# A change to a kernel

A Trainium2 kernel in raw Bass. Each change is traced through the code before it is run; then its result is given, and at the end why.

## The inputs

From the reference program:

~~~python
kernel_name = 'mk_flamingo_gated_d4_seqx_r8_67a261'
~~~

The reference program's inputs, by name, type and shape:

~~~text
x: float32 [8, 128, 128]
ctx_1024: float32 [8, 128, 128]
fside_BxSxS2_0: float32 [8, 128, 128]
mask_BxSxS2_ik1: int32 [8, 128, 128]
g_xattn: float32 [4]
g_ffn: float32 [4]
L0_xattn_igate_w: float32 [8, 384]
L0_xattn_igate_b: float32 [8]
L0_xattn_fgate_w: float32 [8, 384]
L0_xattn_fgate_b: float32 [8]
L0_xattn_ln_scale: float32 [128]
L0_ffn_Wr: float32 [8, 128]
L0_ffn_br: float32 [8]
L0_ffn_W1: float32 [8, 512, 128]
L0_ffn_b1: float32 [8, 512]
L0_ffn_W2: float32 [8, 128, 512]
L0_ffn_b2: float32 [8, 128]
L1_xattn_wq_w: float32 [128, 128]
L1_xattn_wq_b: float32 [128]
L1_xattn_wk_w: float32 [128, 128]
L1_xattn_wk_b: float32 [128]
L1_xattn_wv_w: float32 [128, 128]
L1_xattn_wv_b: float32 [128]
L1_xattn_dense_w: float32 [128, 128]
L1_xattn_dense_b: float32 [128]
L1_ffn_packed_weight: int32 [4096]
L1_ffn_weight_scale: float32 [1]
L1_ffn_bias: float32 [128]
L2_xattn_wq_k: float32 [128, 128]
L2_xattn_wq_b: float32 [128]
L2_xattn_wk_k: float32 [128, 128]
L2_xattn_wk_b: float32 [128]
L2_xattn_wv_k: float32 [128, 128]
L2_xattn_wv_b: float32 [128]
L2_xattn_wo_k: float32 [128, 128]
L2_xattn_wo_b: float32 [128]
L2_ffn_gate_w: float32 [64, 128]
L2_ffn_w_gate: float32 [64, 96, 128]
L2_ffn_w_up: float32 [64, 96, 128]
L2_ffn_w_down: float32 [64, 128, 96]
L3_xattn_wq: float32 [128, 128]
L3_xattn_wk: float32 [128, 128]
L3_xattn_wv: float32 [128, 128]
L3_xattn_wo: float32 [128, 128]
L3_xattn_rel_bias: float32 [32, 16]
L3_ffn_router_w: float32 [128, 8]
L3_ffn_gate_w: float32 [8, 128, 128]
L3_ffn_up_w: float32 [8, 128, 128]
L3_ffn_down_w: float32 [8, 128, 128]
L3_ffn_shared_gate_w: float32 [128, 256]
L3_ffn_shared_up_w: float32 [128, 256]
L3_ffn_shared_down_w: float32 [256, 128]
~~~

## The kernel

This version passes the check below. Parts that the changes do not touch are left out, as marked.

~~~python
from contextlib import ExitStack
import numpy as np
import concourse.bass as bass
from concourse import mybir
NB, S, D = 8, 128, 128
TOK = NB * S
HALF = TOK // 2
F0, E0 = 512, 8
F2, E2, K2 = 96, 64, 8
F3, E3 = 128, 8
H0, DH0 = 8, 16
NH, DH = 16, 8
# ... lines 13 to 30 left out
def gated_mix_program(nc, t, out):
    fp32, fp16, bf16 = mybir.dt.float32, mybir.dt.float16, mybir.dt.bfloat16
    i32, u32 = mybir.dt.int32, mybir.dt.uint32
    ALU, ACT, AX = mybir.AluOpType, mybir.ActivationFunctionType, mybir.AxisListType.X
    ctx = ExitStack()
    with ctx:
# ... lines 37 to 39 left out
        def sem(name):
            if name not in sems:
                sems[name] = ctx.enter_context(nc.semaphore(name))
            return sems[name]
# ... lines 44 to 49 left out
        X = sb("X", [128, NB, D])
        XN = sb("XN", [128, NB, D])
        XH, XL = sb("XH", [128, NB, S], fp16), sb("XL", [128, NB, S], fp16)
# ... lines 53 to 59 left out
        EYE, EYEH = sb("EYE", [128, 128]), sb("EYEH", [128, 128], fp16)
# ... lines 61 to 69 left out
        MV = sb("MV", [128, NB, 2])
        EPS = sb("EPS", [128, 1])
        VE, RSTD = sb("VE", [128, NB]), sb("RSTD", [128, NB])
# ... lines 73 to 78 left out
        CW = sb("CW", [128, NB, 128], fp16)
        CT = sb("CT", [128, TOK], fp16)
        WRH, WRL = sb("WRH", [128, 8, 128], fp16), sb("WRL", [128, 8, 128], fp16)
        BQK, LOB = sb("BQK", [128, 3, 2, 4]), sb("LOB", [128, 3, 2, 4])
        LOM = sb("LOM", [128, 2])
        V32 = sb("V32", [128, NB, NH, 32])
        ONE8 = sb("ONE8", [128, 4, 32])
        MB = sb("MB", [128, 2, 4, 128], fp16)
        MF = sb("MF", [128, 3, NH])
        QX = sb("QX", [128, 2, 4, S], fp16)
        REC = sb("REC", [128, 128])
        AT = sb("AT", [128, 2, S])
        ATH, ATL = sb("ATH", [128, 2, S], fp16), sb("ATL", [128, 2, S], fp16)
# ... lines 92 to 99 left out
        def bank(i, n=1):
            return PS[:, 512 * i:512 * (i + n)]
# ... lines 102 to 105 left out
        PF, PG = (piece(at, 2048).rearrange("p (g n) -> p g n", g=4) for at in (0, 2048))
        TLO = piece(6144, 2048, fp16).rearrange("p (e n) -> p e n", e=4)
        KU, QU = (piece(at, 4 * TOK, fp16).rearrange("p (g b s) -> p g b s", g=4, b=NB) for at in (8192, 10240))
        TBF = (piece(2048, 2048), piece(4096, 2048))
        TBH, TBL = (piece(at, 4096, fp16).rearrange("p (i n) -> p i n", i=2) for at in (12288, 14336))
# ... lines 111 to 132 left out
        SG, TG, HF = (piece(at, 1024).rearrange("p (i n) -> p i n", i=2) for at in (1024, 2048, 3072))
# ... lines 134 to 136 left out
        WT = sb("WT", [128, 128], fp16)
# ... lines 138 to 140 left out
        XQ, XQT = (piece(at, NB * D, fp16).rearrange("p (b d) -> p b d", b=NB) for at in (4096, 5120))
        def products(pe, dst, pairs, start=True, stop=True):
            for i, (l, r) in enumerate(pairs):
                last = pe.matmul(dst, l, r, start=start and i == 0, stop=stop and i == len(pairs) - 1)
            return last
        def settled(eng, name):
            eng.sem_inc(sem("settled_" + name), 1)
# ... lines 148 to 150 left out
        def sp_loads(sp):
            for name, dst, src in (
                ("x", X[:], t["x"]), ("eye", EYE[:], t["eye"]), ("wsmall", WF[:], t["wsmall"]), ("ctxt", CF[:], t["ctxt"]),
                ("gb", GB[:], t["gb"]), ("bqk", BQK[:], t["bqk"]), ("lom", LOM[:], t["lom"]), ("ctok", CTOK, t["ctok"]), ("ar", AR[:], t["ar"]), ("al", AL[:], t["al"]),
                ("ndel", NDEL[:], t["ndel"]), ("caus", CAUS[:], t["caus"]), ("jm2", JM2[:], t["jm2"]),
                ("brow", BF[:], t["brow"]), ("one8", ONE8[:], t["one8"]),
            ):
                sp.dma_start(dst, src).then_inc(sem("ld_" + name), 16)
        def act_loads(act):
            for name, dst, src in (
# ... lines 161 to 164 left out
            ):
                act.dma_start(dst[:], src).then_inc(sem("ld_" + name), 16)
# ... lines 167 to 183 left out
        def split(dve, hi, lo, src, k):
            dve.tensor_copy(hi, src).then_inc(sem("split"), 1)
            dve.wait_ge(sem("split"), 2 * k + 1)
            dve.tensor_tensor(lo, src, hi, ALU.subtract).then_inc(sem("split"), 1)
        def dve_weights(dve):
# ... lines 189 to 191 left out
            for a in range(2):
                wq = WF[:, W_ATT[a]:W_ATT[a] + 128]
                dve.tensor_scalar(wq, wq, DH ** -0.5, None, ALU.mult).then_inc(sem("scaled"), 1)
                dve.tensor_scalar(BQK[:, a, 0, :], BQK[:, a, 0, :], DH ** -0.5, None, ALU.mult).then_inc(sem("scaled"), 1)
            dve.wait_ge(sem("scaled"), 4)
            for i in range(2):
                dve.tensor_scalar(LOB[:, :, i, :], BQK[:, :, i, :], LOM[:, i:i + 1], None, ALU.mult).then_inc(sem("lob"), 1)
# ... lines 199 to 201 left out
            threefold(dve, 0)
# ... lines 203 to 213 left out
        def dve_consts(dve):
            dve.wait_ge(sem("ld_eye"), 16)
            dve.tensor_copy(EYEH[:], EYE[:]).then_inc(sem("eyes"), 1)
            dve.tensor_scalar(DGH[:], EYE[:], MASK_HI, None, ALU.mult).then_inc(sem("eyes"), 1)
            dve.tensor_scalar(DGL[:], EYE[:], MASK_LO, None, ALU.mult).then_inc(sem("eyes"), 1)
            dve.wait_ge(sem("ld_masks"), 16)
            for i, m in enumerate((NMA, NMB)):
                dve.tensor_scalar(m[:].rearrange("p b s -> p (b s)"), MI[:, i, :], -MASK_UNIT, MASK_UNIT,
                                  ALU.mult, ALU.add).then_inc(sem("eyes"), 1)
            dve.wait_ge(sem("gains_done"), 1)
            dve.wait_ge(sem("ld_lns"), 16)
            dve.tensor_scalar(LSG[:], LNS[:], G[:, 0:1], None, ALU.mult).then_inc(sem("eyes"), 1)
            dve.wait_ge(sem("ld_fb1"), 16)
            dve.tensor_scalar(FB1G[:], FB1[:], G[:, 5:6], None, ALU.mult).then_inc(sem("eyes"), 1)
        def ln_stats(dve, k, b, s, src=X):
            dve.bn_stats(STAT[:, s, :], src[:, b, :]).then_inc(sem("ln_stat"), 1)
        def ln_mean(dve, k, b, s):
            dve.wait_ge(sem("ln_stat"), NB * k + b + 1)
            if not (isinstance(b, int) and s == b):
                dve.wait_ge(sem("ln_xn"), NB * k + b)
            dve.bn_aggr(MV[:, s, :], STAT[:, s, :]).then_inc(sem("ln_mv"), 1)
        def ln_rstd(pool, k, b, s):
            pool.wait_ge(sem("ln_mv"), NB * k + b + 1)
# ... lines 237 to 245 stand in the diff
                ln_stats(dve, k, b, b, src)
            for b in range(NB):
                ln_mean(dve, k, b, b)
            for b in range(NB):
                ln_apply(dve, k, b, b, b, src)
        def norm_pool(pool, k):
            for b in range(NB):
                ln_rstd(pool, k, b, b)
        def turn_pe(pe, j, k):
            if j == 0:
                pe.wait_ge(sem("ld_eye"), 16)
            for b in range(NB):
                pe.wait_ge(sem("ln_xn"), NB * k + b + 1)
                pe.transpose(bank(b // 4)[:, 128 * (b % 4):128 * (b % 4) + 128], XN[:, b, :], EYE[:])\
                    .then_inc(sem("xt_turned"), 1)
        def turn_act(act, j):
            for i in range(2):
                act.wait_ge(sem("xt_turned"), NB * j + 4 * (i + 1))
                act.activation(XH[:, 4 * i:4 * i + 4, :].rearrange("p b s -> p (b s)"), bank(i), ACT.Copy)\
                    .then_inc(sem("xt_high"), 4)
        def turn_dve(dve, j):
            for i in range(2):
                dve.wait_ge(sem("xt_high"), NB * j + 4 * (i + 1))
# ... lines 269 to 284 stand in the diff
        CLh = [CLO[:, 4 * i:4 * i + 4, :].rearrange("p b s -> p (b s)") for i in range(2)]
        def gates_pe(pe):
            pe.wait_ge(sem("split"), 4)
            for i in range(2):
                pairs = []
                for c, (rh, rl) in ((1, (CHh, CLh)), (2, (CHh, CLh)), (0, (XHh, XLh))):
                    w = slice(W_GATES + 40 * c, W_GATES + 40 * c + 40)
                    pairs += three(WH[:, w], WL[:, w], rh[i], rl[i])
                products(pe, bank(6 + i)[0:40, :], pairs[:6], stop=False)
                pe.wait_ge(sem("xt_low"), 4 * i + 4)
                products(pe, bank(6 + i)[0:40, :], pairs[6:], start=False).then_inc(sem("gates"), 1)
        def gates_act(act):
            act.wait_ge(sem("gates"), 2)
            act.wait_ge(sem("ld_gb"), 16)
            act.activation(IG, bank(6, 2)[0:H0, :], ACT.Identity, bias=GB[0:H0, :]).then_inc(sem("g_biased"), 1)
            act.activation(FG, bank(6, 2)[32:32 + H0, :], ACT.Identity, bias=GB[32:32 + H0, :])\
                .then_inc(sem("g_biased"), 1)
            act.wait_ge(sem("g_negabs"), 1)
            act.activation(EG, EG, ACT.Exp).then_inc(sem("g_exp"), 1)
# ... lines 304 to 307 left out
        def gates_dve(dve):
            dve.wait_ge(sem("g_biased"), 2)
            dve.wait_ge(sem("consts"), CONSTS)
            dve.scalar_tensor_tensor(EG, FG, -1.0, FG, ALU.mult, ALU.min).then_inc(sem("g_negabs"), 1)
            dve.wait_ge(sem("g_exp"), 2)
            dve.scalar_tensor_tensor(LF, FG, 0.0, EG, ALU.min, ALU.subtract).then_inc(sem("g_rows"), 1)
            dve.wait_ge(sem("g_rows"), 1)
            dve.tensor_tensor_scan(CS, RST[:, 0, :], LF, 0.0, ALU.mult, ALU.add).then_inc(sem("g_rows"), 1)
            dve.wait_ge(sem("g_rows"), 2)
            dve.tensor_tensor(AG, IG, CS, ALU.subtract).then_inc(sem("g_rows"), 1)
# ... lines 318 to 321 left out
        def n_pe(pe):
            pe.wait_ge(sem("g_rows"), 5)
            for b in range(NB):
                pe.transpose(bank(5)[:, H0 * b:H0 * b + H0], NG[:, S * b:S * b + S], EYE[0:H0, 0:H0])\
# ... lines 326 to 328 left out
        def mlstm_pool(pool, b, u, first=False):
# ... lines 330 to 333 left out
            pool.tensor_tensor(QSH[:, u], over(XH[:, b, :], 2), JM2[:], ALU.mult).then_inc(sem("m_prep"), 1)
            pool.tensor_tensor(QSL[:, u], over(XL[:, b, :], 2), JM2[:], ALU.mult).then_inc(sem("m_prep"), 1)
            pool.tensor_tensor(AR[0:H0, u, :].rearrange("p (h s) -> p h s", h=H0), over(row(MG, b), H0),
                               NDEL[:].rearrange("p (h s) -> p h s", h=H0), ALU.mult).then_inc(sem("m_prep"), 1)
        def mlstm_pe(pe, b, u, first=False):
            pe.wait_ge(sem("m_prep"), 5 * b + 5)
            pe.wait_ge(sem("m_al"), b + 1)
            for w in range(2):
                if not first:
                    pe.wait_ge(sem("m_c"), 2 * b + w - 1)
                for g in (2 * w, 2 * w + 1):
                    r = slice(32 * g, 32 * g + 32)
                    last = products(pe, bank(6 * w + g % 2)[:, 0:256],
# ... lines 347 to 349 left out
                last.then_inc(sem("m_qk"), 1)
# ... lines 351 to 354 left out
        def mlstm_pv(pe, b, u, first=False):
            for w in range(2):
# ... lines 357 to 359 left out
                for h in range(4 * w, 4 * w + 4):
                    p = slice(128 * (h % 4), 128 * (h % 4) + 128)
                    last = products(pe, bank(4)[:, 17 * h:17 * h + 17],
                                    [(CMH[:, u, w, p], V17H[:, b, h, :]), (CML[:, u, w, p], V17H[:, b, h, :]),
                                     (CMH[:, u, w, p], V17L[:, b, h, :])])
            last.then_inc(sem("m_pv"), 1)
        def mlstm_al(act, b, u, first=False):
            if not first:
                act.wait_ge(sem("m_arg"), 2 * b - 2)
            act.activation(AL[32:32 + H0, u, :], row(AG, b), ACT.Copy).then_inc(sem("m_al"), 1)
        def mlstm_act(act, b, u, first=False):
# ... lines 371 to 373 left out
            for w in range(2):
# ... lines 375 to 377 left out
                act.activation(CMH[:, u, w, :], CM[:, w, :], ACT.Copy).then_inc(sem("m_hi"), 1)
        def mlstm_out(act, b):
            act.wait_ge(sem("m_pv"), b + 1)
            act.activation(OA[:, b].rearrange("p h d -> p (h d)"), bank(4)[:, 0:136], ACT.Copy)\
                .then_inc(sem("m_out"), 1)
        def mlstm_dve(dve, b, u, first=False):
# ... lines 384 to 388 left out
            for w in range(2):
# ... lines 390 to 393 left out
                dve.tensor_tensor(CM[:, w, :].rearrange("p (g n) -> p g n", g=2),
                                  bank(6 * w, 2).rearrange("p (g n) -> p g n", g=2)[:, :, 0:256],
                                  DM[:, w, :].rearrange("p (g n) -> p g n", g=2), ALU.mult).then_inc(sem("m_c"), 1)
            for w in range(2):
                dve.wait_ge(sem("m_hi"), 2 * b + w + 1)
                dve.tensor_tensor(CML[:, u, w, :], CM[:, w, :], CMH[:, u, w, :], ALU.subtract)\
                    .then_inc(sem("m_lo"), 1)
        def mlstm_finish_dve(dve):
# ... lines 402 to 404 left out
            dve.scalar_tensor_tensor(NRM[:], sums[:, :, DH0], -1.0, sums[:, :, DH0], ALU.mult, ALU.max)\
# ... lines 406 to 411 left out
            dve.reciprocal(EN[:], NRM[:]).then_inc(sem("m_fin"), 1)
            dve.wait_ge(sem("m_fin"), 4)
            dve.tensor_tensor(HHID.rearrange("p b (h d) -> p (b h) d", h=H0), sums[:, :, 0:DH0], along(EN[:], DH0),
                              ALU.mult).then_inc(sem("m_fin"), 1)
# ... lines 416 to 418 left out
            dve.tensor_tensor(HHID, XN[:], over(LSG[:], NB), ALU.mult).then_inc(sem("m_fin"), 1)
            dve.wait_ge(sem("m_fin"), 6)
            dve.tensor_tensor(X[:], X[:], HHID, ALU.add).then_inc(sem("m_fin"), 1)
# ... lines 422 to 424 left out
        def route_pe(pe, m):
            E, w = ROUTES[m]
            ws = slice(w, w + E)
            logits = bank(2)[:, 0:NB * E].rearrange("p (b e) -> p b e", b=NB)
            pe.wait_ge(sem("split"), 2 * 5)
            pe.wait_ge(sem("xt_low"), NB * MOE_TURN[m])
            for b in range(NB):
                pairs = [(XH[:, b, :], WH[:, ws]), (XL[:, b, :], WH[:, ws]), (XH[:, b, :], WL[:, ws])]
                if m == 0:
                    pairs += [(ONES[0:1, :], BH[:, B_R0:B_R0 + E]), (ONES[0:1, :], BL[:, B_R0:B_R0 + E])]
                last = products(pe, logits[:, b, :], pairs)
            last.then_inc(sem("r_logits"), 1)
            pe.wait_ge(sem("r_weights"), m + 1)
            turned = bank(3).bitcast(fp16)
            for b in range(NB):
                last = pe.transpose(turned[:, 128 * b:128 * b + 128], CW[:, b, :], EYEH[:])
            last.then_inc(sem("r_turned"), 1)
        def route_act(act, m):
# ... lines 443 to 447 left out
            act.activation(CT[:], bank(3).bitcast(fp16), ACT.Copy).then_inc(sem("r_ct"), 1)
        def route_dve(dve, m):
# ... lines 450 to 462 left out
            if m == 1:
# ... lines 464 to 466 left out
                step(dve.tensor_tensor(lm, lg, along(M8[:, :, 0], E), ALU.subtract))
# ... lines 468 to 470 left out
                step(dve.tensor_tensor(le, le, lk, ALU.mult))
                step(dve.tensor_reduce(ZS[:, 1, :], le, AX, ALU.add))
                step(dve.scalar_tensor_tensor(ZS[:, 2, :], ZS[:, 0, :], 1e-20, ZS[:, 1, :], ALU.mult, ALU.add))
                step(dve.reciprocal(ZS[:, 3, :], ZS[:, 2, :]))
                step(dve.tensor_tensor(le, le, along(ZS[:, 3, :], E), ALU.mult))
                step(dve.tensor_copy(CW[:, :, 0:E], le))
                dve.tensor_tensor(CW[:, :, E:2 * E], le, CW[:, :, 0:E], ALU.subtract).then_inc(sem("r_weights"), 1)
# ... lines 478 to 480 left out
            if m == 2:
                step(dve.tensor_tensor(lm, lg, along(M8[:, :, 0], E), ALU.subtract))
# ... lines 483 to 493 left out
            step(dve.reciprocal(ZS[:, 1, :], ZS[:, 0, :]))
            step(dve.tensor_tensor(le, le, along(ZS[:, 1, :], E), ALU.mult))
            step(dve.tensor_tensor(le, le, lk, ALU.mult))
            step(dve.memset(CW[:, :, E:E + 1], 1.0))
            step(dve.tensor_copy(CW[:, :, 0:E], le))
            dve.tensor_tensor(CW[:, :, 16:16 + E], le, CW[:, :, 0:E], ALU.subtract).then_inc(sem("r_weights"), 1)
        MOE = (dict(n=CH0, at=0, gat=0, gated=False), dict(n=CH2, at=CH0, gat=0, gated=True),
               dict(n=CH3, at=CH0 + CH2, gat=CH2, gated=True))
        def moe_sp(sp, m, c, u, first=False):
            M = MOE[m]
# ... lines 504 to 517 left out
        def moe_pool_up(pool, m, c, u, h, first=False):
            M = MOE[m]
# ... lines 520 to 526 left out
            pool.tensor_tensor(UL[:, u, 0:n], UF[:, u, 0:n], UH[:, u, 0:n], ALU.subtract)\
                .then_inc(sem("e_up_ready"), 1)
        def moe_pool_down(pool, m, c, u, h, first=False):
            M = MOE[m]
# ... lines 531 to 537 left out
            pool.tensor_tensor(DNL[:, u, :], DF[:, u, :], DNH[:, u, :], ALU.subtract)\
                .then_inc(sem("e_down_ready"), 1)
        def moe_pe_up(pe, m, c, u, h, hf, first=False):
            M = MOE[m]
# ... lines 542 to 562 left out
        def moe_act_silu(act, m, c, u, hf, first=False):
            M = MOE[m]
# ... lines 565 to 577 left out
        def moe_act_high(act, m, c, u, hf, early=False):
# ... lines 579 to 582 left out
            act.activation(HHI[:, u, hf, :], HF[:, hf, :], ACT.Copy).then_inc(sem("e_high"), 1)
        def moe_dve_hidden(dve, m, c, u, hf, first=False):
            M = MOE[m]
# ... lines 586 to 589 left out
            if M["gated"]:
                dve.wait_ge(sem("e_up"), 2 * ga + hf + 1)
                dve.tensor_tensor(TG[:, hf, :], SG[:, hf, :], bank(2 + hf), ALU.mult).then_inc(sem("e_gated"), 1)
                dve.wait_ge(sem("e_gated"), 2 * ga + hf + 1)
            dve.wait_ge(sem("e_weight"), 2 * a + hf + 1)
            src = TG if M["gated"] else SG
            dve.tensor_tensor(HF[:, hf, :], src[:, hf, :], bank(4 + hf), ALU.mult).then_inc(sem("e_hidden"), 1)
        def moe_dve_low(dve, m, c, u, hf):
            a = MOE[m]["at"] + c
            dve.wait_ge(sem("e_high"), 2 * a + hf + 1)
            dve.tensor_tensor(HLO[:, u, hf, :], HF[:, hf, :], HHI[:, u, hf, :], ALU.subtract).then_inc(sem("e_low"), 1)
        def chunks(eng, m, step):
# ... lines 602 to 604 left out
            with eng.Fori(0, n // 2 - 1) as i:
# ... lines 606 to 615 left out
        def moe_pe(pe, m):
            n = MOE[m]["n"]
            pe.wait_ge(sem("r_ct"), m + 1)
            pe.wait_ge(sem("xt_low"), NB * MOE_TURN[m])
# ... lines 620 to 632 left out
            for b in range(NB):
                last = pe.transpose(bank(b // 4)[:, 128 * (b % 4):128 * (b % 4) + 128],
                                    YS[:, 128 * b:128 * b + 128], EYE[:])
                if b % 4 == 3:
                    last.then_inc(sem("y_turned"), 1)
        def moe_act(act, m):
# ... lines 639 to 651 left out
            act.activation(YS[:], bank(6, 2), ACT.Copy).then_inc(sem("y_out"), 1)
        def moe_dve(dve, m):
            n = MOE[m]["n"]
            def step(c, u, h):
                static = isinstance(c, int)
                for hf in range(2):
                    moe_dve_hidden(dve, m, c, u, hf, first=m == 0 and static and c == 0)
                for hf in range(2):
                    moe_dve_low(dve, m, c, u, hf)
            chunks(dve, m, step)
            g = 4 + (0, 2, 3)[m]
            for i in range(2):
                dve.wait_ge(sem("y_turned"), 2 * m + i + 1)
                xs = X[:, 4 * i:4 * i + 4, :].rearrange("p b d -> p (b d)")
                dve.scalar_tensor_tensor(xs, bank(i), G[:, g:g + 1], xs, ALU.mult, ALU.add).then_inc(sem("x_moe"), 1)
            dve.wait_ge(sem("x_moe"), 2 * (m + 1))
        ATT = (dict(nm=1, masks=3, at=0), dict(nm=3, masks=4, at=3 * NB), dict(nm=1, masks=3, at=7 * NB))
        PROJ = 18
        def proj_steps(a, which):
            jobs = [("v", i, 0) for i in range(2)] + [(c, i, g) for c in "kq" for i in range(2) for g in range(4)]
# ... lines 672 to 681 stand in the diff
            for e, dst, c, i, g in proj_steps(a, which):
                if e % PROJ >= 4:
                    pe.wait_ge(sem("p_lo"), e - 3)
                elif e % PROJ == 0 and a > 0:
                    pe.wait_ge(sem("x_att"), NB * a)
                if c == "v":
                    v, o = slice(W_ATT[a] + 256, W_ATT[a] + 384), B_ATT[min(a, 1)] + 256
                    for b in range(4 * i, 4 * i + 4):
                        pairs = three(CHI[:, b, :], CLO[:, b, :], WH[:, v], WL[:, v])
                        if a < 2:
                            pairs += [(ONES[0:1, :], w[:, o:o + 128]) for w in (BH, BL)]
                        last = products(pe, dst[:, 128 * (b % 4):128 * (b % 4) + 128], pairs)
                else:
                    w = 4 * "qk".index(c) + g
                    rh, rl = (XHh[i], XLh[i]) if c == "q" else (CHh[i], CLh[i])
                    last = products(pe, dst, three(WRH[:, w], WRL[:, w], rh, rl))
                last.then_inc(sem("p_done"), 1)
        def proj_act(act, a, which):
            for e, bk, c, i, g in proj_steps(a, which):
                act.wait_ge(sem("p_done"), e + 1)
                if c == "v":
                    if a == 0 and i == 0:
                        act.wait_ge(sem("consts32"), 2)
                    dst = bass.AP(V32[:].tensor, V32[:, 4 * i, 0, 0:1].offset,
                                  [V32[:].ap[0], [4 * 32, 16], [32 + DH, 4], [1, DH]])
                    act.activation(dst, bk.rearrange("p (x j d) -> p x j d", j=4, d=DH), ACT.Copy).then_inc(sem("p_lo"), 1)
                else:
                    if e % PROJ == 2 and a == 0:
# ... lines 710 to 713 left out
        def proj_dve(dve, a, which):
            for e, bk, c, i, g in proj_steps(a, which):
                if c == "v":
                    continue
                dve.wait_ge(sem("p_hi"), e - 2 * a - 1)
                dst = (KU if c == "k" else QU)[:, g, 4 * i:4 * i + 4, :].rearrange("p b s -> p (b s)")
                dve.scalar_tensor_tensor(dst, bk, BQK[:, a, "qk".index(c), g:g + 1], TLO[:, e % 4, :], ALU.add, ALU.subtract)\
                    .then_inc(sem("p_lo"), 1)
        def att_rows(pe, a, b, p):
            n = NB * a + b
            if p == 0 and b in (0, 4):
                pe.wait_ge(sem("p_lo"), PROJ * a + (14 if b == 0 else 18))
            if 4 * n + 2 * p:
                pe.wait_ge(sem("a_max"), 4 * n + 2 * p)
            for g in range(4):
                for j in (2 * p, 2 * p + 1):
                    r = slice(32 * j, 32 * j + 3 * DH)
                    last = pe.matmul(bank(j % 2)[:, 128 * g:128 * g + 128], QU[r, g, b, :], KU[r, g, b, :],
                                     start=g == 0, stop=a == 0 and g == 3)
                    if a == 0 and g == 3:
                        last.then_inc(sem("a_rows"), 1)
            for j in (2 * p, 2 * p + 1):
                if a == 1:
                    products(pe, bank(j % 2), [(d[:], over(NMA[:, b, :], 4)) for d in (DGH, DGL)], start=False)\
                        .then_inc(sem("a_rows"), 1)
                if a == 2:
                    products(pe, bank(j % 2), [(FLIP[:], biased(TBH[:, 0], j))], start=False).then_inc(sem("a_rows"), 1)
        def biased(table, j):
            return table.rearrange("p (g j s) -> p g j s", g=4, j=4)[:, :, j, :]
        def att_max(dve, a, b, u, j):
            n = NB * a + b
            dve.wait_ge(sem("a_rows"), 4 * n + j + 1)
            src = bank(j % 2).rearrange("p (g s) -> p g s", g=4)
            dst = MF[:, 0, 4 * j:4 * j + 4] if a == 1 else MB[:, u, :, 32 * j + 24]
            dve.tensor_reduce(dst, src, AX, ALU.max, negate=True).then_inc(sem("a_max"), 1)
        def att_max_split(dve, a, b, u):
# ... lines 750 to 755 left out
            dve.tensor_scalar(mb[:, :, :, 24], mf[0], 1.0 / MAX_UNITS[0], None, ALU.mult).then_inc(sem("a_msplit"), 1)
            dve.wait_ge(sem("a_msplit"), s(1))
            dve.scalar_tensor_tensor(mf[1], mb[:, :, :, 24], -MAX_UNITS[0], mf[0], ALU.mult, ALU.add).then_inc(sem("a_msplit"), 1)
            dve.wait_ge(sem("a_msplit"), s(2))
            dve.tensor_scalar(mb[:, :, :, 25], mf[1], 1.0 / MAX_UNITS[1], None, ALU.mult).then_inc(sem("a_msplit"), 1)
            dve.wait_ge(sem("a_msplit"), s(3))
            dve.scalar_tensor_tensor(mf[2], mb[:, :, :, 25], -MAX_UNITS[1], mf[1], ALU.mult, ALU.add).then_inc(sem("a_msplit"), 1)
            dve.wait_ge(sem("a_msplit"), s(4))
            dve.tensor_copy(mb[:, :, :, 26], mf[2]).then_inc(sem("a_msplit"), 1)
        def att_max_pe(pe, a, b, u):
            n = NB * a + b
            if a == 1:
                pe.wait_ge(sem("a_msplit"), 5 * b + 5)
            else:
                pe.wait_ge(sem("a_max"), 4 * n + 4)
            if n == 0:
                pe.wait_ge(sem("consts32"), 2)
            else:
                pe.wait_ge(sem("a_qx"), n)
            for g in range(4):
                last = pe.transpose(bank(6).bitcast(fp16)[:, 128 * g:128 * g + 128], MB[:, u, g, :], EYEH[:])
            last.then_inc(sem("a_mt"), 1)
# ... lines 778 to 784 left out
        def att_cols(pe, a, b, u, p):
# ... lines 786 to 790 left out
            for g in range(4):
                for j in (2 * p, 2 * p + 1):
                    r = slice(32 * j, 32 * j + 32)
                    last = pe.matmul(bank(2 + j % 2)[:, 128 * g:128 * g + 128], KU[r, g, b, :], QX[r, u, g, :],
                                     start=g == 0, stop=a == 0 and g == 3)
                    if a == 0 and g == 3:
                        last.then_inc(sem("a_cols"), 1)
            for j in (2 * p, 2 * p + 1):
                if a == 1:
                    products(pe, bank(2 + j % 2), [(d[:], over(NMB[:, b, :], 4)) for d in (DGH, DGL)], start=False)\
                        .then_inc(sem("a_cols"), 1)
                if a == 2:
                    products(pe, bank(2 + j % 2), [(FLIP[:], biased(tb[:, 1], j)) for tb in (TBH, TBL)], start=False)\
                        .then_inc(sem("a_cols"), 1)
        def att_exp(act, a, b, u, j):
            n = NB * a + b
            act.wait_ge(sem("a_cols"), 4 * n + j + 1)
            if n:
                act.wait_ge(sem("a_pv"), 4 * n + j - 3)
            act.activation(PF[:, j, :], bank(2 + j % 2), ACT.Exp).then_inc(sem("a_exp"), 1)
        def att_group(pool, b, j):
            pool.wait_ge(sem("a_exp"), 4 * (NB + b) + j + 1)
            pool.tensor_tensor(PG[:, j, :].rearrange("p (g s) -> p g s", g=4),
                               PF[:, j, :].rearrange("p (g s) -> p g s", g=4), over(GPT[:, b, :], 4), ALU.mult)\
                .then_inc(sem("a_group"), 1)
        def att_pv(pe, a, b, u, j):
            n = NB * a + b
# ... lines 818 to 853 stand in the diff
                pairs += [(ONES[0:1, :], BH[:, o]), (ONES[0:1, :], BL[:, o])]
            products(pe, bank(7)[:, 0:128], pairs).then_inc(sem("a_out"), 1)
        def att_x(dve, a, b, u):
            n = NB * a + b
            dve.wait_ge(sem("a_out"), n + 1)
            dve.scalar_tensor_tensor(X[:, b, :], bank(7)[:, 0:128], G[:, a + 1:a + 2], X[:, b, :], ALU.mult, ALU.add)\
                .then_inc(sem("x_att"), 1)
        NEXT = ((4, None), (6, 4), (8, 6))
# ... lines 862 to 966 stand in the diff
            pe.matmul(bank(3)[0:NH, :], RB[:], OH[:].rearrange("k i n -> k (i n)"), start=True, stop=True)\
                .then_inc(sem("t5_values"), 1)
        def t5_act(act):
            act.wait_ge(sem("t5_values"), 1)
            act.activation(TV[:].rearrange("h i n -> h (i n)"), bank(3)[0:NH, :], ACT.Copy).then_inc(sem("t5_values"), 1)
        def t5_sp(sp):
            sp.wait_ge(sem("t5_values"), 2)
            sp.dma_start(t["t5"], TV[:]).then_inc(sem("t5_out"), 16)
            sp.wait_ge(sem("t5_out"), 16)
            sp.wait_ge(sem("x_moe"), 2)
            for i in range(2):
# ... lines 978 to 992 stand in the diff
            dve.wait_ge(sem("q_step"), 4)
            dve.tensor_scalar(WT[:].rearrange("p (k o) -> p k o", k=4), PKE[:], -1.0, None, ALU.add)\
                .then_inc(sem("q_step"), 1)
            dve.wait_ge(sem("ln_xn"), 5 * NB)
            dve.tensor_reduce(AMX[:, 0, :], XN[:], AX, ALU.max, apply_absolute_value=True).then_inc(sem("q_step"), 1)
            dve.wait_ge(sem("q_step"), 6)
            dve.tensor_scalar(AMX[:, 1, :], AMX[:, 0, :], 1e-5, None, ALU.max).then_inc(sem("q_step"), 1)
            dve.wait_ge(sem("q_step"), 7)
            dve.reciprocal(AMX[:, 2, :], AMX[:, 1, :]).then_inc(sem("q_step"), 1)
            dve.wait_ge(sem("q_step"), 8)
            dve.tensor_scalar(AMX[:, 3, :], AMX[:, 2, :], 127.0, None, ALU.mult).then_inc(sem("q_step"), 1)
            dve.wait_ge(sem("q_step"), 9)
            dve.tensor_tensor(XS[:], XN[:], along(AMX[:, 3, :], D), ALU.mult).then_inc(sem("q_step"), 1)
            dve.reciprocal(AMX[:, 0, :], AMX[:, 3, :]).then_inc(sem("q_step"), 1)
            dve.wait_ge(sem("q_step"), 11)
            dve.tensor_scalar(XS[:], XS[:], ROUND, ROUND, ALU.add, ALU.subtract).then_inc(sem("q_step"), 1)
            dve.wait_ge(sem("ld_wsc"), 16)
            dve.tensor_scalar(AMX[:, 1, :], AMX[:, 0, :], WSC[:, 0:1], G[:, 5:6], ALU.mult, ALU.mult)\
# ... lines 1011 to 1014 left out
            for i in range(2):
                dve.wait_ge(sem("q_product"), i + 1)
                dve.tensor_tensor(XS[:, 4 * i:4 * i + 4, :], bank(4 + i).rearrange("p (b d) -> p b d", b=4),
                                  along(AMX[:, 1, 4 * i:4 * i + 4], D), ALU.mult).then_inc(sem("q_step"), 1)
            dve.wait_ge(sem("q_step"), 15)
            dve.tensor_tensor(X[:], X[:], XS[:], ALU.add).then_inc(sem("x_quant"), 1)
            dve.wait_ge(sem("x_quant"), 1)
            dve.tensor_tensor(X[:], X[:], over(FB1G[:], NB), ALU.add).then_inc(sem("x_quant"), 1)
            dve.wait_ge(sem("x_quant"), 2)
        def quant_pe(pe):
            pe.wait_ge(sem("q_rounded"), 1)
            turned = bank(3).bitcast(fp16)
            for b in range(NB):
                last = pe.transpose(turned[:, 128 * b:128 * b + 128], XQ[:, b, :], EYEH[:])
            last.then_inc(sem("q_turned"), 1)
            pe.wait_ge(sem("q_xt"), 1)
            for b in range(NB):
                last = pe.matmul(bank(4 + b // 4)[:, 128 * (b % 4):128 * (b % 4) + 128], XQT[:, b, :], WT[:],
                                 start=True, stop=True)
                if b % 4 == 3:
                    last.then_inc(sem("q_product"), 1)
        def quant_act(act):
            act.wait_ge(sem("q_turned"), 1)
            act.activation(XQT[:].rearrange("p b s -> p (b s)"), bank(3).bitcast(fp16), ACT.Copy)\
# ... lines 1039 to 1042 left out
        def _(sp):
# ... lines 1044 to 1049 left out
            sp.dma_start(out, X[:]).then_inc(sem("stored"), 16)
            sp.wait_ge(sem("stored"), 16)
        @block.gpsimd
        def _(pool):
            pool_consts(pool)
            norm_pool(pool, 0)
            pool.wait_ge(sem("g_rows"), 5)
            pool.wait_ge(sem("xt_low"), NB)
            for name in ("jm2", "ar", "ndel"):
                pool.wait_ge(sem("ld_" + name), 16)
            mlstm_pool(pool, 0, 0, first=True)
            mlstm_pool(pool, 1, 1, first=True)
            with pool.Fori(1, NB // 2) as i:
                mlstm_pool(pool, 2 * i, 0)
                mlstm_pool(pool, 2 * i + 1, 1)
            pool.memset(V32[:], 0.0).then_inc(sem("consts32"), 1)
            pool.memset(MB[:], 0.0).then_inc(sem("consts32"), 1)
            norm_pool(pool, 1)
            norm_pool(pool, 2)
            moe_pool(pool, 0)
            norm_pool(pool, 3)
            att_pool(pool, 0)
# ... lines 1072 to 1077 stand in the diff
            moe_pool(pool, 2)
        @block.scalar
        def _(act):
            act_loads(act)
            turn_act(act, 0)
            gates_act(act)
            act.wait_ge(sem("ld_al"), 16)
            mlstm_al(act, 0, 0, first=True)
            mlstm_al(act, 1, 1, first=True)
            mlstm_act(act, 0, 0, first=True)
            mlstm_al(act, 2, 0)
            mlstm_act(act, 1, 1, first=True)
            mlstm_out(act, 0)
            with act.Fori(1, NB // 2 - 1) as i:
                mlstm_al(act, 2 * i + 1, 1)
                mlstm_act(act, 2 * i, 0)
                mlstm_out(act, 2 * i - 1)
                mlstm_al(act, 2 * i + 2, 0)
                mlstm_act(act, 2 * i + 1, 1)
# ... lines 1097 to 1164 left out
        def _(pe):
# ... lines 1166 to 1184 left out
            pe.wait_ge(sem("xt_low"), NB * 3)
# ... lines 1186 to 1190 left out
            pe.wait_ge(sem("xt_low"), NB * 4)
# ... lines 1192 to 1197 left out
            pe.wait_ge(sem("xt_low"), NB * 6)
# ... lines 1199 to 1305 left out
~~~

## The check

Each version is built for the chip and then run in the instruction-level simulator with its race detector on. The run must end, and the outputs must be finite and agree with the reference within bounds. A version can fail by a data race, a semaphore race, a deadlock, NaN or inf, wrong values, a read of memory that it has not written, or a refusal by the build. The simulator fills memory that was never written with NaN and refuses most reads of bytes that still belong to an earlier tile.

## Change 1, to the kernel above

~~~diff
--- before.py
+++ after.py
@@ -237,9 +237,9 @@
             pool.tensor_scalar(VE[:, s:s + 1], MV[:, s, 1:2], 1e-5, None, ALU.add).then_inc(sem("ln_var"), 1)
             pool.wait_ge(sem("ln_var"), NB * k + b + 1)
             pool.tensor_tensor(RSTD[:, s:s + 1], VE[:, s:s + 1], EPS[:], ALU.pow).then_inc(sem("ln_rstd"), 1)
-        def ln_apply(dve, k, b, s, to, src=X):
-            dve.wait_ge(sem("ln_rstd"), NB * k + b + 1)
-            dve.tensor_scalar(XN[:, to, :], src[:, b, :], MV[:, s, 0:1], RSTD[:, s:s + 1],
+        def ln_apply(eng, k, b, s, to, src=X):
+            eng.wait_ge(sem("ln_rstd"), NB * k + b + 1)
+            eng.tensor_scalar(XN[:, to, :], src[:, b, :], MV[:, s, 0:1], RSTD[:, s:s + 1],
                               ALU.subtract, ALU.mult).then_inc(sem("ln_xn"), 1)
         def norm_dve(dve, k, src=X):
             for b in range(NB):
@@ -269,16 +269,17 @@
                 dve.tensor_tensor(XL[:, 4 * i:4 * i + 4, :].rearrange("p b s -> p (b s)"), bank(i),
                                   XH[:, 4 * i:4 * i + 4, :].rearrange("p b s -> p (b s)"),
                                   ALU.subtract).then_inc(sem("xt_low"), 4)
-        def turn_one_pe(pe, j, k, b, u):
+        def turn_one_pe(pe, a, j, k, b):
             pe.wait_ge(sem("ln_xn"), NB * k + b + 1)
             pe.wait_ge(sem("xt_low"), NB * j + b)
-            pe.transpose(bank(5)[:, 0:128], XN[:, u, :], EYE[:]).then_inc(sem("xt_turned"), 1)
+            pe.wait_ge(sem("x_att"), NB * a + min(b + 2, NB))
+            pe.transpose(bank(7)[:, 128:256], XN[:, b, :], EYE[:]).then_inc(sem("xt_turned"), 1)
         def turn_one_act(act, j, b):
             act.wait_ge(sem("xt_turned"), NB * j + b + 1)
-            act.activation(XH[:, b, :], bank(5)[:, 0:128], ACT.Copy).then_inc(sem("xt_high"), 1)
+            act.activation(XH[:, b, :], bank(7)[:, 128:256], ACT.Copy).then_inc(sem("xt_high"), 1)
         def turn_one_dve(dve, j, b):
             dve.wait_ge(sem("xt_high"), NB * j + b + 1)
-            dve.tensor_tensor(XL[:, b, :], bank(5)[:, 0:128], XH[:, b, :], ALU.subtract).then_inc(sem("xt_low"), 1)
+            dve.tensor_tensor(XL[:, b, :], bank(7)[:, 128:256], XH[:, b, :], ALU.subtract).then_inc(sem("xt_low"), 1)
         XHh = [XH[:, 4 * i:4 * i + 4, :].rearrange("p b s -> p (b s)") for i in range(2)]
         XLh = [XL[:, 4 * i:4 * i + 4, :].rearrange("p b s -> p (b s)") for i in range(2)]
         CHh = [CHI[:, 4 * i:4 * i + 4, :].rearrange("p b s -> p (b s)") for i in range(2)]
@@ -672,10 +673,10 @@
             for e, (c, i, g) in enumerate(jobs):
                 if c in which:
                     yield PROJ * a + e, bank((2, 3, 6, 7)[e % 4]), c, i, g
-        def threefold(dve, a):
+        def threefold(eng, a):
             for dst, src in ((WRH, WH), (WRL, WL)):
                 src = src[:, W_ATT[a]:W_ATT[a] + 256].rearrange("p (x d) -> p x d", d=DH)
-                dve.tensor_copy(dst[:].rearrange("p w (j c d) -> p (w j) c d", j=4, c=4)[:, :, 0:3, :],
+                eng.tensor_copy(dst[:].rearrange("p w (j c d) -> p (w j) c d", j=4, c=4)[:, :, 0:3, :],
                                 src.unsqueeze(2).to_broadcast([128, 32, 3, DH])).then_inc(sem("threefold"), 1)
         def proj_pe(pe, a, which):
             pe.wait_ge(sem("threefold"), 2 * a + 2)
@@ -818,36 +819,46 @@
             if n == 0 and j == 0:
                 pe.wait_ge(sem("ld_one8"), 16)
             pe.wait_ge(sem("a_exp"), 4 * n + j + 1)
-            if j == 0 and n:
-                pe.wait_ge(sem("a_norm"), n)
+            if j == 0 and n >= 2:
+                pe.wait_ge(sem("a_norm"), n - 1)
             for g in range(4):
-                pe.matmul(bank(4)[32 * g:32 * g + 32, 128:256], ONE8[:, j, :], PF[:, j, 128 * g:128 * g + 128],
+                pe.matmul(bank(4 + u)[32 * g:32 * g + 32, 128:256], ONE8[:, j, :], PF[:, j, 128 * g:128 * g + 128],
                           start=j == 0, stop=j == 3, skip_group_check=True)
             if a == 1:
                 pe.wait_ge(sem("a_group"), 4 * b + j + 1)
             src = PG if a == 1 else PF
             for g in range(4):
-                last = pe.matmul(bank(4)[32 * g:32 * g + 32, 0:128], V32[:, b, 4 * g + j, :], src[:, j, 128 * g:128 * g + 128],
+                last = pe.matmul(bank(4 + u)[32 * g:32 * g + 32, 0:128], V32[:, b, 4 * g + j, :], src[:, j, 128 * g:128 * g + 128],
                                  start=False, stop=j == 3, skip_group_check=True)
             last.then_inc(sem("a_pv"), 1)
         def att_norm(dve, a, b, u):
             n = NB * a + b
             dve.wait_ge(sem("a_pv"), 4 * n + 4)
-            dve.reciprocal(REC[:], bank(4)[:, 128:256]).then_inc(sem("a_rec"), 1)
+            dve.reciprocal(REC[:], bank(4 + u)[:, 128:256]).then_inc(sem("a_rec"), 1)
             dve.wait_ge(sem("a_rec"), n + 1)
-            dve.tensor_tensor(AT[:, u, :], bank(4)[:, 0:128], REC[:], ALU.mult).then_inc(sem("a_norm"), 1)
+            if n >= 2:
+                dve.wait_ge(sem("a_at_lo"), n - 1)
+            dve.tensor_tensor(AT[:, u, :], bank(4 + u)[:, 0:128], REC[:], ALU.mult).then_inc(sem("a_norm"), 1)
         def att_high(act, a, b, u):
             n = NB * a + b
             act.wait_ge(sem("a_norm"), n + 1)
+            if n >= 2:
+                act.wait_ge(sem("a_out"), n - 1)
             act.activation(ATH[:, u, :], AT[:, u, :], ACT.Copy).then_inc(sem("a_at_hi"), 1)
-        def att_low(dve, a, b, u):
+        def att_low(eng, a, b, u):
             n = NB * a + b
-            dve.wait_ge(sem("a_at_hi"), n + 1)
-            dve.tensor_tensor(ATL[:, u, :], AT[:, u, :], ATH[:, u, :], ALU.subtract).then_inc(sem("a_at_lo"), 1)
+            eng.wait_ge(sem("a_at_hi"), n + 1)
+            if n >= 2:
+                eng.wait_ge(sem("a_out"), n - 1)
+            eng.tensor_tensor(ATL[:, u, :], AT[:, u, :], ATH[:, u, :], ALU.subtract).then_inc(sem("a_at_lo"), 1)
         def att_out(pe, a, b, u):
             n = NB * a + b
             o = slice(W_ATT[a] + 384, W_ATT[a] + 512)
             pe.wait_ge(sem("a_at_lo"), n + 1)
+            if n:
+                pe.wait_ge(sem("x_att"), n)
+            if NEXT[a][1] and b >= 2:
+                pe.wait_ge(sem("xt_low"), NB * NEXT[a][1] + b - 1)
             pairs = three(ATH[:, u, :], ATL[:, u, :], WH[:, o], WL[:, o])
             if a < 2:
                 o = slice(B_ATT[a] + 384, B_ATT[a] + 512)
@@ -862,105 +873,134 @@
         def att_pe(pe, a):
             k, j = NEXT[a]
             if a == 2:
-                pe.wait_ge(sem("t5_split"), 3)
+                pe.wait_ge(sem("t5_split"), 12)
                 pe.wait_ge(sem("ld_flip"), 16)
             att_rows(pe, a, 0, 0)
             att_rows(pe, a, 0, 1)
             att_max_pe(pe, a, 0, 0)
+            att_rows(pe, a, 1, 0)
             pe.wait_ge(sem("p_lo"), PROJ * (a + 1))
             for b in range(NB):
-                u, begin, end = b % 2, b == 0, b == NB - 1
-                if not end:
-                    att_rows(pe, a, b + 1, 0)
+                u = b % 2
                 att_cols(pe, a, b, u, 0)
-                if not end:
+                if b + 1 < NB:
                     att_rows(pe, a, b + 1, 1)
-                if not begin:
+                if b >= 1:
                     att_pv(pe, a, b - 1, 1 - u, 2)
                     att_pv(pe, a, b - 1, 1 - u, 3)
                 att_cols(pe, a, b, u, 1)
+                if b + 1 < NB:
+                    att_max_pe(pe, a, b + 1, 1 - u)
+                if b >= 2:
+                    att_out(pe, a, b - 2, u)
+                if b + 2 < NB:
+                    att_rows(pe, a, b + 2, 0)
                 att_pv(pe, a, b, u, 0)
                 att_pv(pe, a, b, u, 1)
-                if not end:
-                    att_max_pe(pe, a, b + 1, 1 - u)
-                if j and b >= 2:
-                    turn_one_pe(pe, j, k, b - 2, u)
-                if not begin:
-                    att_out(pe, a, b - 1, 1 - u)
+                if j and b >= 3:
+                    turn_one_pe(pe, a, j, k, b - 3)
             att_pv(pe, a, NB - 1, 1, 2)
             att_pv(pe, a, NB - 1, 1, 3)
+            att_out(pe, a, NB - 2, 0)
             if j:
-                turn_one_pe(pe, j, k, NB - 2, 0)
+                turn_one_pe(pe, a, j, k, NB - 3)
             att_out(pe, a, NB - 1, 1)
             if j:
-                turn_one_pe(pe, j, k, NB - 1, 1)
+                turn_one_pe(pe, a, j, k, NB - 2)
+                turn_one_pe(pe, a, j, k, NB - 1)
         def att_act(act, a):
             k, j = NEXT[a]
             for b in range(NB):
-                u, begin = b % 2, b == 0
-                att_exp(act, a, b, u, 0)
-                att_exp(act, a, b, u, 1)
-                if not begin:
+                u = b % 2
+                for i in range(4):
+                    att_exp(act, a, b, u, i)
+                if b >= 1:
                     att_high(act, a, b - 1, 1 - u)
-                att_exp(act, a, b, u, 2)
-                att_exp(act, a, b, u, 3)
-                if j and b >= 2:
-                    turn_one_act(act, j, b - 2)
+                if j and b >= 3:
+                    turn_one_act(act, j, b - 3)
             att_high(act, a, NB - 1, 1)
             if j:
-                turn_one_act(act, j, NB - 2)
-                turn_one_act(act, j, NB - 1)
+                for b in range(NB - 3, NB):
+                    turn_one_act(act, j, b)
         def att_dve(dve, a):
             k, j = NEXT[a]
-            if a < 2:
-                threefold(dve, a + 1)
+            own = a == 1
+            def residual(b):
+                att_x(dve, a, b, b % 2)
+                dve.wait_ge(sem("x_att"), NB * a + b + 1)
+                ln_stats(dve, k, b, b)
+                ln_mean(dve, k, b, b)
             for i in range(4):
                 att_max(dve, a, 0, 0, i)
             att_max_split(dve, a, 0, 0)
             att_max_dve(dve, a, 0, 0)
             for b in range(NB):
-                u, begin, end = b % 2, b == 0, b == NB - 1
+                u, end = b % 2, b == NB - 1
                 if not end:
-                    for i in range(4):
-                        att_max(dve, a, b + 1, 1 - u, i)
+                    att_max(dve, a, b + 1, 1 - u, 0)
+                    att_max(dve, a, b + 1, 1 - u, 1)
+                if own and b >= 2:
+                    att_low(dve, a, b - 2, u)
+                if j and b >= 4:
+                    turn_one_dve(dve, j, b - 4)
+                if not end:
+                    att_max(dve, a, b + 1, 1 - u, 2)
+                    att_max(dve, a, b + 1, 1 - u, 3)
                     att_max_split(dve, a, b + 1, 1 - u)
-                if not begin:
+                if b >= 1:
                     att_norm(dve, a, b - 1, 1 - u)
                 if not end:
                     att_max_dve(dve, a, b + 1, 1 - u)
+                if own and b >= 3:
+                    ln_apply(dve, k, b - 3, b - 3, b - 3)
                 if b >= 2:
-                    ln_apply(dve, k, b - 2, u, u if j else b - 2)
-                if not begin:
-                    att_low(dve, a, b - 1, 1 - u)
-                if j and b >= 2:
-                    turn_one_dve(dve, j, b - 2)
-                if not begin:
-                    att_x(dve, a, b - 1, 1 - u)
-                    dve.wait_ge(sem("x_att"), NB * a + b)
-                    ln_stats(dve, k, b - 1, 1 - u)
-                    ln_mean(dve, k, b - 1, 1 - u)
-                if a == 0 and end:
-                    t5_dve(dve)
-            ln_apply(dve, k, NB - 2, 0, 0 if j else NB - 2)
+                    residual(b - 2)
+            if own:
+                att_low(dve, a, NB - 2, 0)
+            if j:
+                turn_one_dve(dve, j, NB - 4)
             att_norm(dve, a, NB - 1, 1)
-            att_low(dve, a, NB - 1, 1)
+            if own:
+                ln_apply(dve, k, NB - 3, NB - 3, NB - 3)
+            residual(NB - 2)
+            if j:
+                turn_one_dve(dve, j, NB - 3)
+            if own:
+                att_low(dve, a, NB - 1, 1)
+                ln_apply(dve, k, NB - 2, NB - 2, NB - 2)
+            residual(NB - 1)
             if j:
                 turn_one_dve(dve, j, NB - 2)
-            att_x(dve, a, NB - 1, 1)
-            dve.wait_ge(sem("x_att"), NB * (a + 1))
-            ln_stats(dve, k, NB - 1, 1)
-            ln_mean(dve, k, NB - 1, 1)
-            ln_apply(dve, k, NB - 1, 1, 1 if j else NB - 1)
+            if own:
+                ln_apply(dve, k, NB - 1, NB - 1, NB - 1)
             if j:
                 turn_one_dve(dve, j, NB - 1)
         def att_pool(pool, a):
-            for b in range(NB):
+            k = NEXT[a][0]
+            for b in range(NB):
+                u = b % 2
                 if a == 1:
                     for j in range(4):
                         att_group(pool, b, j)
-                if b:
-                    ln_rstd(pool, NEXT[a][0], b - 1, 1 - b % 2)
-            ln_rstd(pool, NEXT[a][0], NB - 1, 1)
+                    if b >= 2:
+                        ln_rstd(pool, k, b - 2, b - 2)
+                    continue
+                if b >= 2:
+                    ln_rstd(pool, k, b - 2, b - 2)
+                    ln_apply(pool, k, b - 2, b - 2, b - 2)
+                if b >= 1:
+                    att_low(pool, a, b - 1, 1 - u)
+                if a == 0 and b == 0:
+                    threefold(pool, 1)
+                if a == 0 and 1 <= b < 7:
+                    t5_pool(pool, 2 * b - 2)
+                    t5_pool(pool, 2 * b - 1)
+            if a != 1:
+                att_low(pool, a, NB - 1, 1)
+            for b in (NB - 2, NB - 1):
+                ln_rstd(pool, k, b, b)
+                if a != 1:
+                    ln_apply(pool, k, b, b, b)
         def t5_pe(pe):
             pe.wait_ge(sem("ld_rb"), 16)
             pe.wait_ge(sem("ld_oh"), 16)
@@ -978,15 +1018,18 @@
                 windows = bass.AP(t["t5"].tensor, 256 * i, [[1, 128], [512, NH], [1, S]])
                 sp.dma_start(TBF[i].rearrange("p (h s) -> p h s", h=NH), windows)\
                     .then_inc(sem("t5_in"), 16)
-        def t5_dve(dve):
-            dve.wait_ge(sem("t5_in"), 32)
-            for i in range(2):
-                dve.tensor_copy(TBH[:, i, :], TBF[i]).then_inc(sem("t5_split"), 1)
-            dve.wait_ge(sem("t5_split"), 2)
-            dve.tensor_tensor(TBL[:, 1, :], TBF[1], TBH[:, 1, :], ALU.subtract).then_inc(sem("t5_split"), 1)
+        def t5_pool(pool, q):
+            if q == 0:
+                pool.wait_ge(sem("t5_in"), 32)
+            s = slice(512 * (q % 4), 512 * (q % 4) + 512)
+            if q < 8:
+                pool.tensor_copy(TBH[:, q // 4, s], TBF[q // 4][:, s]).then_inc(sem("t5_split"), 1)
+            else:
+                pool.wait_ge(sem("t5_split"), 8)
+                pool.tensor_tensor(TBL[:, 1, s], TBF[1][:, s], TBH[:, 1, s], ALU.subtract).then_inc(sem("t5_split"), 1)
         def quant_dve(dve):
             dve.wait_ge(sem("ld_pk"), 16)
-            dve.wait_ge(sem("t5_split"), 3)
+            dve.wait_ge(sem("t5_split"), 12)
             for k in range(4):
                 dve.tensor_scalar(PKE[:, k, :], PKI[:], 2 * k, 3, ALU.logical_shift_right, ALU.bitwise_and)\
                     .then_inc(sem("q_step"), 1)
@@ -1072,6 +1115,7 @@
             norm_pool(pool, 5)
             pool.wait_ge(sem("ld_gpt"), 16)
             att_pool(pool, 1)
+            threefold(pool, 2)
             moe_pool(pool, 1)
             norm_pool(pool, 7)
             att_pool(pool, 2)
~~~

### Trace

1. The hunks in order.
 - `ln_apply(eng, ...)`: the engine becomes a parameter; touches XN, X, MV, RSTD and `ln_xn`.
 - `turn_one_*`: bank 5 columns 0:128 become bank 7 columns 128:256, XN slot b, with a new `x_att` wait.
 - `threefold(eng, a)`: the engine becomes a parameter; writes WRH and WRL.
 - `att_pv`, `att_norm`, `att_high`, `att_low`, `att_out`: PV alternates banks 4 and 5; the wait on `a_norm` goes from n to n - 1; new waits on `a_at_lo`, `a_out`, `x_att`, `xt_low`.
 - `att_pe`, `att_act`, `att_dve`, `att_pool`: reordered; Pool takes `att_low` and `ln_apply` for a = 0 and 2, plus `threefold(pool, 1)` and the t5 split.
 - `t5_pool`: twelve 512-column pieces; the shown `t5_split` waits go from 3 to 12.
 - Pool main: `threefold(pool, 2)` after `att_pool(pool, 1)`.

2. Bank 7, shared by `att_out` (PE), `att_x` (DVE) and the turns. Can PE write it while ACT or DVE reads? The PSUM page of the Trainium skill makes two engines in one bank and quadrant a collision even at different columns. Take a = 1, PE trip 5: `att_out(3)` waits `x_att` 11 (blocks 0..2) and `xt_low` 32+2, so turns 0 and 1 are done. The turn issued just before it, in trip 4, is turn(1). Then turn(2) waits `x_att` 8+4, so `att_x(3)` is done, and `xt_low` 34. Tail: `att_out(6)` waits `xt_low` 37 after turn(4); turn(5) waits `x_att` 15; `att_out(7)` waits `xt_low` 38; turns 6 and 7 wait `x_att` 16. ACT reads before DVE through `xt_high`. These waits close the bank.

3. Banks 4 and 5. For n = 2, `pe.wait_ge(sem("a_norm"), n - 1)` wants 1, which is block 0's final read of bank 4. For n = 3 it wants 2, block 1 in bank 5. The start matmuls of j = 0 clear the bits of all four quadrants, then the V32 matmuls overwrite columns 0:128 and accumulate for j = 1..3. No second start falls inside the group. The bank is right.

4. AT, ATH, ATL. `att_norm` n waits `a_at_lo` n-1, so low(n-2) has read AT[u]; that low waited for high(n-2). `att_high` and `att_low` wait `a_out` n-1, so out(n-2) has read ATH and ATL. Operands of the work moved to Pool are all SBUF: AT, ATH, ATL, X, XN, MV, RSTD, TBF, TBH, TBL, WH, WL, WRH and WRL. No PSUM operand reaches Pool. REC is written and read only by DVE, and the read after write has `a_rec`.

5. Is there a cycle? In PE trip b, `att_out(b-2)` needs low(b-2). For a = 0 that sits in Pool trip b-1, behind rstd(b-3), which needs residual(b-3) in DVE trip b-1, which needs out(b-3) in PE trip b-1. DVE `att_norm(b-1)` wants low(b-3), Pool trip b-2. `att_rows(b+2, 0)` wants `a_max` through block b+1, taken in DVE trip b before anything that needs later PE work. For a = 1, turn(b-3) wants `ln_apply(b-3)` in DVE trip b, behind rstd(b-3) in Pool trip b-1. Each dependency goes backward, so no cycle appears.

6. Early `att_rows(pe, a, 1, 0)`: block 1 lies in half i = 0, and block 0's rows waited for `PROJ * a + 14`, which is v 2, k 8, q 4. It waits `a_max` 4 for banks 0 and 1. It closes.

7. t5: q = 0..7 write TBH in four pieces per table, and q = 8..11 write TBL[:, 1] after `t5_split` 8. The total is 12. Trips b = 1..6 give q 0..11. TBF[0] overlaps PG, which Pool writes later at a = 1, behind its own wait on `t5_split` 8; XQ overlaps TBF[1], and `quant_dve` waits for 12. Both ranges close.

8. `threefold` on Pool. What orders its writes of WRH and WRL after the PE reads of the previous weights? The reads are in `proj_pe(a, which)`: `three(WRH[:, w], WRL[:, w], rh, rl)` for k and q. The old `att_dve` ran it after `proj_dve` had waited on `p_hi`, which follows `p_done`. That DVE position has been removed.
 In the new `att_pool(pool, 0)`, trip b = 0: `if a == 1` is false; `if b >= 2` is false; `if b >= 1` is false; then `if a == 0 and b == 0: threefold(pool, 1)`. `threefold` consists of two `tensor_copy` calls and contains no wait.

9. Could an earlier Pool wait order it? The Pool program prints `moe_pool(pool, 0)`, `norm_pool(pool, 3)`, `att_pool(pool, 0)` with nothing between. The last wait before the write is inside `ln_rstd(pool, 3, 7, 7)`: `ln_mv` 32, then its own `ln_var`. The first is met by DVE statistics, the second by Pool's own `tensor_scalar`.
 The q projection of a = 0 reads XHh and XLh, made from XN of norm 3. The chain is `ln_rstd` 32, `ln_xn` 32, PE transposes, `xt_high`, `xt_low`, then the q matmuls with WRH and WRL. PE's main program has `pe.wait_ge(sem("xt_low"), NB * 3)`, which matches the third turn. So the q reads depend on the very `ln_rstd` that immediately precedes Pool's copies. They come later than that point, and nothing makes Pool wait for them.

10. Could the reverse ordering exist, with PE waiting for Pool's copies? `proj_pe(pe, 0, ...)` waits `threefold` 2 * 0 + 2 = 2, already met by DVE's `threefold(dve, 0)`. Count 4 is required only for a = 1. So neither side orders the other: Pool writes WRH and WRL while PE reads them for block q, and possibly for k. The bytes are the same: the copies cover `[:, :, 0:3, :]` of all the weight groups. The first copy would probably land before the q matmuls, replacing Wq of attention 0 by that of attention 1, so the values would be wrong as well.

11. The other call, `threefold(pool, 2)` after `att_pool(pool, 1)`: the last `ln_rstd` of k = 6 needs residual 7, which follows every projection of a = 1. It is ordered, and `proj_pe(2)` waits for 6. XN written by Pool at k = 4 and 8 follows `ln_mv` of that block, itself downstream of the previous turn through the projection. The mixed increments of `ln_xn` and `a_at_lo` change engine only between attentions, behind those chains.

12. Weighing. Bank 7, PV banks, staging buffers, t5 counts and issue orders close. The unwaited `threefold(pool, 1)` at trip 0 stands on every schedule: Pool writes WRH and WRL with no order against the PE reads of projection 0. Wrong values would follow from the same fault, but the race detector should meet the unordered accesses first. A semaphore complaint on `threefold` is less likely, as the count 2 comes from DVE long before. The forecast is a data race on WRH/WRL.

Verdict before the run: it fails with a data race (chance of passing: 6 in 100).

### Result

The version failed with a data race.

~~~text
RaceCondition: Single-core race (core 0)
WRITE(WRH) without proper synchronization with prior op READ(WRH) which is PE instruction #897, but this WRITE is only synchronized with PE instructions through #855.
Prior Instruction I-4402 :  PE Matmult out=[dt.float32@PS_set+3072:[[4096, 128], [1, 512]]] in=[dt.float16@CLO_set:[[1024, 128], [1, 512]], dt.float16@WRH_set+512:[[1024, 128], [1, 128]]] start_tensor_calc=False stop_tensor_calc=False tile_size=(128, 128) tile_position=(0, 0) 
Current Instruction I-603 :  PL TensorCopy out=[dt.float16@WRH_set:[[1024, 128], [32, 32], [1, 24]]] in=[dt.float16@WH_set+640:[[1736, 128], [8, 32], [0, 3], [1, 8]]]  update:S[threefold]++1
~~~

## Trying a fix

Steps 8 to 10 found it: Pool I-603 is `threefold(pool, 1)` overwriting WRH. PE #897 is attention 0's key product e = 2 (WRH+512, PS+3072: w = 4, bank 6), and Pool knows PE only through #855. Pool needs a wait on all 18 `p_done` increments.

~~~diff
--- before.py
+++ after.py
@@ -992,4 +992,5 @@
                     att_low(pool, a, b - 1, 1 - u)
                 if a == 0 and b == 0:
+                    pool.wait_ge(sem("p_done"), PROJ)
                     threefold(pool, 1)
                 if a == 0 and 1 <= b < 7:
~~~

Count 18 arrives with the last product of attention 0, so both copies follow every read of WRH and WRL. Later `p_done` increments need `threefold` 4, hence come after this wait. Projection 0 needs only Pool work issued before `att_pool(pool, 0)`, so no cycle is seen. The remaining risk is a fault that this early race hid, in the reordered attention or the left-out lines. Chance of passing: 80 in 100.

The patched version passed the check.

The run confirms that the wait on `p_done` at `PROJ` closes the race and that no other fault shows in the simulator; the patched version was not run on a chip. The patch cures the fault. The last of the 18 products is a q product that reads WRH and WRL, so the count is no larger than needed. It gives up only the overlap of Pool's copies with projection 0. `threefold(pool, 2)` needs no mending.

## Why change 1 failed

A write must be ordered after the earlier reads of the same bytes, as the message states; the Trainium skill's architecture page adds that engines run independently and order each other only through semaphores. Before the change the copies stood at the head of `att_dve`, on DVE, likely behind `proj_dve` and its `p_hi` waits, whose place is on left-out lines. A chip has the same hazard: k or q products could read attention 1's weights.

The trace in hindsight. The forecast was right. Steps 8 to 10 decided it: no wait in `threefold(pool, 1)`, and no return wait on PE, whose `threefold` count of 2 was already met. Step 10 named "block q, and possibly for k"; the message names a k read, which settles that doubt. The `p_hi` link in step 8 and the placement of norm 3 before the q projection in step 9 rested on left-out lines. The pass of the patched version bears out, for the simulator, that banks 4, 5 and 7 and the t5 counts hold.

To carry over. When a write that refills a shared buffer moves to another engine, list the reads of the old contents and find what orders the write after all of them, by a direct wait on the new engine or through a chain of waits; the waits of the old engine do not travel with it.
